# A change to a kernel

A Trainium2 kernel in raw Bass. Each change is traced through the code before it is run; then its result is given, and at the end why.

## The inputs

From the reference program:

~~~python
kernel_name = 'mk_gnn_resnorm_d4_gnn_r16_1fafc5'
~~~

The reference program's inputs, by name, type and shape:

~~~text
x: float32 [3125, 96]
src: int32 [53125]
dst: int32 [53125]
edge_attr_32: float32 [53125, 32]
L1_gnn_W1_msg: float32 [96, 96]
L1_gnn_W1_edge: float32 [32, 96]
L1_gnn_W1_root: float32 [96, 96]
L1_gnn_b1: float32 [96]
L1_gnn_W2_msg: float32 [96, 96]
L1_gnn_W2_edge: float32 [32, 96]
L1_gnn_W2_root: float32 [96, 96]
L1_gnn_b2: float32 [96]
L3_gnn_W1: float32 [96, 96]
L3_gnn_b1: float32 [96]
L3_gnn_gn_weight: float32 [96]
L3_gnn_gn_bias: float32 [96]
L3_gnn_gn_mean_scale: float32 [96]
L3_gnn_W2: float32 [96, 96]
L3_gnn_b2: float32 [96]
~~~

## The kernel

This version passes the check below. Parts that the changes do not touch are left out, as marked.

~~~python
import concourse.bass as bass
from concourse import mybir
from contextlib import ExitStack, contextmanager
F32 = mybir.dt.float32
F16 = mybir.dt.float16
BF16 = mybir.dt.bfloat16
I32 = mybir.dt.int32
ALU = mybir.AluOpType
ACT = mybir.ActivationFunctionType
X_AXIS = mybir.AxisListType.X
N, F, DE, E = 3125, 96, 32, 53125
P = 125
T = N // P
C = E // P
SRC_MID = N // 2
# ... lines 16 to 20 left out
W = 25
S = P // W
NW = N // W
WK = -(-E // (NW * K))
WIN = WK * K
HOTW = T * W + 1
ATW = N + 3
BLK = 4
BANK = 512
G = 5
GE = G * P
HB = 5
# ... lines 33 to 36 left out
    def __call__(self, ins):
        self.n += 1
        ins.then_inc(self.sem, 1)
        self.eng.wait_ge(self.sem, self.n)
@contextmanager
def phase_semaphores(nc):
    made = []
    def sem(name):
        made.append(nc.alloc_semaphore(name=name))
        return made[-1]
    yield sem
    nc.clear_and_free_semaphores(made)
    nc.all_engine_barrier()
def build(nc, x, src, dst, src_cols, ea_t, w, out):
    top = ExitStack()
    with top:
        def keep(name, shape, dt):
            return top.enter_context(nc.sbuf_tensor(name, shape, dt))
        def sem(name):
            return top.enter_context(nc.semaphore(name))
        at = keep("counts", [P, T, ATW], F16)
        ident = keep("ident", [128, 128], F32)
        ident16 = keep("ident16", [P, P], F16)
        dinv = keep("dinv", [P, T], F32)
        dinv_lo = keep("dinv_lo", [P, T], F32)
        dsqrt = keep("dsqrt", [P, T], F32)
        has_in = keep("has_in", [P, T], F32)
        end_idx = keep("end_idx", [P, T], I32)
        start_f = keep("start_f", [1, T], F32)
        ev_d = nc.dram_tensor("edge_values", (E + WIN, 3), F32).ap()
# ... lines 67 to 73 stand in the diff
                   root_d=root_d, scan_d=scan_d, w=w)
        xs = keep("x_state", [P, T, F], F32)
        ctx["deg"] = keep("deg", [P, T], F32)
        ctx["x_loaded"] = x_loaded = sem("x_loaded")
        build_counts(ctx, src, dst, xs, x)
        degrees(ctx)
        with ExitStack() as st:
            hs = hop_state(ctx, st, "l0")
            hops(ctx, "l0", hs, xs, 1.0, 0.0, 0, 2, norm=xs)
        with ExitStack() as st:
            y1 = st.enter_context(nc.sbuf_tensor("y1", [P, T, 2 * F], F16))
            node_product(ctx, "c1w", xs, "W1_msg", "W1_root", "b1", y16=y1)
            edge_conv(ctx, "c1", src_cols, ea_t, "W1_edge", y1)
        with ExitStack() as st:
            y2 = st.enter_context(nc.sbuf_tensor("y2", [P, T, 2 * F], F16))
            with ExitStack() as s2:
                c1 = s2.enter_context(nc.sbuf_tensor("c1", [P, T, F], F32))
                conv_result(ctx, "c1r", c1, None)
                node_product(ctx, "c2w", c1, "W2_msg", "W2_root", "b2", y16=y2)
            edge_conv(ctx, "c2", src_cols, ea_t, "W2_edge", y2)
        with ExitStack() as st:
            c2 = st.enter_context(nc.sbuf_tensor("c2", [P, T, F], F32))
            conv_result(ctx, "c2r", c2, xs)
        with ExitStack() as st:
            hs = hop_state(ctx, st, "l2")
            h = hs["uf"]
            hops(ctx, "l2", hs, xs, 0.9, 0.1, 7, 2, norm=xs)
            node_product(ctx, "g1w", xs, "g_W1", hs=hs)
            hops(ctx, "g1", hs, h, 1.0, 0.0, 0, 1, bias="g_b1")
            node_product(ctx, "g2w", h, "g_W2", hs=hs, graph_norm=True)
            hops(ctx, "g2", hs, h, 1.0, 0.0, 0, 1, bias="g_b2", norm=xs, out=out)
def bc(ap, n):
    return ap.unsqueeze(2).to_broadcast([ap.shape[0], ap.shape[1], n])
def node_view(dram):
    return dram.rearrange("(t p) f -> p t f", p=P)
def build_counts(c, src, dst, xs, x):
    nc = c["nc"]
    with ExitStack() as st:
# ... lines 112 to 118 stand in the diff
            table_rounds(c, s1, s1.enter_context(phase_semaphores(nc)), tab)
def edge_values(c, st, src, dst, tab, xs, x):
    nc, sem, ident = c["nc"], c["sem"], c["ident"]
    def sb(name, shape, dt):
        return st.enter_context(nc.sbuf_tensor(name, shape, dt))
    di, si, pv = sb("di", [P, C], I32), sb("si", [P, C], I32), sb("pv", [P, 1], I32)
    ev = sb("ev", [P, C, 3], F32)
    dstf, srcf, pvf = sb("dstf", [P, C], F32), sb("srcf", [P, C], F32), sb("pvf", [P, 1], F32)
    tile16, sub16 = sb("tile16", [P, C], F16), sb("sub16", [P, C], F16)
    tmp, neq = sb("tmp", [P, C], F32), sb("neq", [P, C], F32)
    mask, src16 = sb("mask", [P, C], BF16), sb("src16", [P, C], F16)
    pidx, fidx = sb("pidx", [K, 1], F32), sb("fidx", [K, K], F32)
    i25 = sb("i25", [P, T], F16)
    flat = c["at"][:, :, :].rearrange("p t d -> p (t d)")
    hot_t = flat[:, 0:C * T].rearrange("p (c t) -> p c t", t=T)
    hot_s = flat[:, C * T + 1:C * (T + S) + 1].rearrange("p (c s) -> p c s", s=S)
    same = sb("same", [P, G, S], F32)
    part, pair = sb("part", [P, G], F32), sb("pair", [P, G, S], F32)
    blk, tl, bin_no = sb("blk", [P, 1], F32), sb("tl", [P, 1], F32), sb("bin_no", [P, S], F32)
    before = sb("before", [P, S, NW], F32)
    hist = sb("hist", [P, S], F32)
    pad = sb("pad", [K, 3 * WK], F32)
    count, most = sb("count", [1, NW], F32), sb("most", [1, 1], F32)
    ps = st.enter_context(nc.psum_tensor("hist_ps", [128, BANK], F32))
    ps2 = st.enter_context(nc.psum_tensor("start_ps", [128, BANK], F32))
    s_dst, s_src, s_prev, s_iota, s_ch = (sem(f"k_{n}") for n in ("dst", "src", "prev", "iota", "chain"))
    s_ev, s_mask, s_hot, s_hist, s_part, s_start, s_store = (
        sem(f"k_{n}") for n in ("ev", "mask", "hot", "hist", "part", "start", "store"))
    dst_v, src_v = (a.rearrange("(p c) -> p c", p=P) for a in (dst, src))
    ev_flat = c["ev_d"].rearrange("e a -> (e a)")
    with nc.Block() as block:
        @block.sync
        def _(sp):
            sp.dma_start(di[:, :], dst_v).then_inc(s_dst, 16)
            sp.dma_start(si[:, :], src_v).then_inc(s_src, 16)
            sp.dma_start(xs[:, :, :], node_view(x)).then_inc(c["x_loaded"], 16)
# ... lines 155 to 163 left out
        def _(act):
            act.wait_ge(s_iota, 1)
            with nc.allow_non_contiguous_dma(reason="the last dst of each partition, single values"):
# ... lines 167 to 169 left out
        def _(pool):
# ... lines 171 to 177 left out
            pool.iota(tab["iota"][:, :], pattern=[[1, HOTW]], base=0, channel_multiplier=0,
                      allow_small_or_imprecise_dtypes=True).then_inc(s_iota, 1)
            pool.iota(tab["wbase"][:, :], pattern=[[W, NW]], base=0, channel_multiplier=0,
                      allow_small_or_imprecise_dtypes=True).then_inc(s_iota, 1)
        @block.vector
        def _(v):
            ch = Chain(v, s_ch)
            def tile_of(out, a, size):
                ch(v.tensor_scalar(out, a, float(size // 2), 1.0 / size, ALU.subtract, ALU.mult))
                ch(v.tensor_scalar(out, out, MAGIC, MAGIC, ALU.add, ALU.subtract))
            v.memset(pad[:, :], -1.0)
            v.memset(tab["start"][:, NW:NW + 1], float(E))
# ... lines 190 to 192 left out
            ch(v.scalar_tensor_tensor(tl[:, :], blk[:, :], -float(T), pidx[0:P, :], ALU.mult, ALU.add))
            for b in range(G):
                v.tensor_scalar(same[:, b, :], blk[:, :].to_broadcast([P, S]), float(b), None, ALU.is_equal)
                v.tensor_scalar(bin_no[:, b:b + 1], tl[:, :], float(S), float(b), ALU.mult, ALU.add)
            ch(v.memset(part[:, :], 0.0))
            for b in range(S):
                v.tensor_scalar(before[:, b, :], fidx[0:P, 0:NW], bin_no[:, b:b + 1], None, ALU.is_gt)
            v.wait_ge(s_dst, 16)
            ch(v.tensor_copy(dstf[:, :], di[:, :]))
            tile_of(tmp[:, :], dstf[:, :], P)
            ch(v.tensor_copy(tile16[:, :], tmp[:, :]))
            v.tensor_tensor(hot_t[:, :, :], bc(tile16[:, :], T), i25[:, :].unsqueeze(1).to_broadcast([P, C, T]), ALU.is_equal)
            ch(v.scalar_tensor_tensor(tmp[:, :], tmp[:, :], -float(P), dstf[:, :], ALU.mult, ALU.add))
            tile_of(tmp[:, :], tmp[:, :], W)
            ch(v.tensor_copy(sub16[:, :], tmp[:, :]))
            v.tensor_tensor(hot_s[:, :, :], bc(sub16[:, :], S), i25[:, 0:S].unsqueeze(1).to_broadcast([P, C, S]),
                            ALU.is_equal).then_inc(s_hot, 1)
            v.wait_ge(s_src, 16)
            v.tensor_copy(ev[:, :, 2], dstf[:, :])
            ch(v.tensor_copy(srcf[:, :], si[:, :]))
            v.tensor_scalar(src16[:, :], srcf[:, :], float(SRC_MID), None, ALU.subtract)
            tile_of(tmp[:, :], srcf[:, :], P)
            v.scalar_tensor_tensor(ev[:, :, 1], tmp[:, :], -float(P), srcf[:, :], ALU.mult, ALU.add)
            v.scalar_tensor_tensor(ev[:, :, 0], tmp[:, :], float(W), dstf[:, :], ALU.mult, ALU.add).then_inc(s_ev, 1)
            v.wait_ge(s_hist, 1)
            ch(v.tensor_tensor(pair[:, :, :], ps[0:P, 0:G * S].rearrange("p (b s) -> p b s", s=S), same[:, :, :], ALU.mult))
            v.reduce_sum(hist[:, :], pair[:, :, :].rearrange("p b s -> p s b"), X_AXIS).then_inc(s_part, 1)
            v.wait_ge(s_start, 1)
            v.tensor_copy(tab["start_i"][:, :], ps2[0:1, 0:NW])
            ch(v.tensor_copy(tab["start"][:, 0:NW], ps2[0:1, 0:NW]))
            ch(v.tensor_tensor(count[:, :], tab["start"][:, 1:NW + 1], tab["start"][:, 0:NW], ALU.subtract))
# ... lines 224 to 233 stand in the diff
            v.tensor_tensor(neq[:, 1:C], dstf[:, 1:C], dstf[:, 0:C - 1], ALU.not_equal)
            ch(v.tensor_tensor(neq[:, 0:1], dstf[:, 0:1], pvf[:, :], ALU.not_equal))
            v.tensor_scalar(mask[:, :], neq[:, :], NEG, None, ALU.mult).then_inc(s_mask, 1)
        @block.tensor
        def _(pe):
            pe.wait_ge(s_hot, 1)
            for g in range(C // G):
                last = pe.matmul(ps[0:P, 0:G * S], hot_t[:, g * G:(g + 1) * G, :].rearrange("p c t -> p (c t)"),
                                 hot_s[:, g * G:(g + 1) * G, :].rearrange("p c s -> p (c s)"),
                                 start=(g == 0), stop=(g == C // G - 1))
            last.then_inc(s_hist, 1)
            pe.wait_ge(s_part, 1)
            for b in range(S):
                last = pe.matmul(ps2[0:1, 0:NW], hist[:, b:b + 1], before[:, b, :], start=(b == 0), stop=(b == S - 1))
            last.then_inc(s_start, 1)
def table_rounds(c, st, sem, tab):
    nc, at, iota, wbase, start_i = c["nc"], c["at"], tab["iota"], tab["wbase"], tab["start_i"]
    def sb(name, shape, dt):
        return st.enter_context(nc.sbuf_tensor(name, shape, dt))
    hot = sb("hot", [K, S, WK, HOTW], F16)
    low = sb("low_hot", [K, S, WK, 128], F16)
    win = sb("win", [K, NW, WK, 3], F32)
    key, lkey = sb("key", [K, S, WK], F32), sb("low_key", [K, S, WK], F32)
    key_n, far, out_by = (sb(n, [K, S, WK], F32) for n in ("key_next", "far", "out_by"))
    ones = sb("deg_ones", [P, 2], F16)
    ps = st.enter_context(nc.psum_tensor("count_ps", [128, 3, 2, BANK], F32))
    ps_deg = st.enter_context(nc.psum_tensor("deg_ps", [128, BANK], F32))
    s_gate, s_step, s_key, s_low, s_hot, s_bank, s_flush, s_one, s_deg = (
        sem(f"t_{n}") for n in ("gate", "step", "key", "low", "hot", "bank", "flush", "one", "deg"))
    s_win = [sem(f"t_win{q}") for q in range(S)]
    slot = [q % 3 for q in range(S)]
    ago = [2, 2, 3, 3, 3]
    FIRST = BLK * P
    POOL_WINDOW = 2
    STEPS = 5
    def pieces(w_slot):
        for b, (lo, hi) in enumerate(((0, FIRST // W), (FIRST // W, T))):
            yield slice(lo, hi), ps[0:P, w_slot, b, 0:(hi - lo) * W].rearrange("p (h d) -> p h d", d=W)
    def products(pe, w_slot, lows, hots):
        for k in range(WK):
            for b, (lo, hi) in enumerate(((0, FIRST), (FIRST, T * W))):
# ... lines 275 to 280 stand in the diff
        yield (lambda: v.tensor_tensor(k_out, edges[0], base, ALU.subtract),
               lambda: v.tensor_tensor(tmp, edges[2], base, ALU.subtract))
        yield (lambda: v.tensor_scalar(l_out, tmp, float(W - 1), None, ALU.subtract),)
        yield (lambda: v.scalar_tensor_tensor(tmp, tmp, -1.0, l_out, ALU.mult, ALU.max),)
        yield (lambda: v.tensor_scalar(tmp, tmp, 0.0, 1.0, ALU.max, ALU.min),)
        yield (lambda: v.scalar_tensor_tensor(l_out, tmp, 128.0, edges[1], ALU.mult, ALU.add),)
    with nc.Block() as block:
        def load(eng, q, n):
            first = eng.value_load(start_i[0:1, bass.ds(n, 1)], min_val=0, max_val=E)
            eng.dma_start(win[:, bass.ds(n, 1), :, :].rearrange("p o k a -> p (o k a)"),
                          edges_from(first)).then_inc(s_win[q], 16)
        def load_next(eng, q, t):
            eng.wait_ge(s_win[q], 16 * t)
            eng.sem_inc(s_gate, 1)
            load(eng, q, t * S + q)
        @block.sync
        def _(sp):
            mine = [q for q in range(S) if q != POOL_WINDOW]
            for q in mine:
                load(sp, q, q)
            with sp.Fori(1, T) as t:
                for q in mine:
                    load_next(sp, q, t)
        @block.gpsimd
        def _(pool):
            pool.sem_inc(s_bank, S)
            pool.sem_inc(s_flush, S)
            load(pool, POOL_WINDOW, POOL_WINDOW)
            def tile(t, more):
                if more:
                    load_next(pool, POOL_WINDOW, t + 1)
                for q in range(S):
                    pool.wait_ge(s_bank, S * t + q + 1)
                    pool.wait_ge(s_key, t + 1)
                    pool.tensor_tensor(low[:, q, :, :], iota[:, 0:128].unsqueeze(1).to_broadcast([K, WK, 128]),
                                       bc(lkey[:, q, :], 128), ALU.subtract).then_inc(s_low, 1)
            with pool.Fori(0, T - 1) as t:
                tile(t, True)
            tile(T - 1, False)
# ... lines 320 to 325 stand in the diff
            def step(now, n):
                for make in now:
                    last = make()
                last.then_inc(s_step, 1)
                return n
            def tile(t, more):
                v.wait_ge(s_step, STEPS * t + STEPS)
                v.wait_ge(s_low, S * t + 1)
                v.wait_ge(s_hot, S * t + 1)
                v.tensor_copy(lkey[:, :, :], out_by[:, :, :])
                v.tensor_copy(key[:, :, :], key_n[:, :, :]).then_inc(s_key, 1)
                v.wait_ge(s_key, t + 1)
                nxt = steps_of(t + 1) if more else None
                for q in range(S):
                    v.wait_ge(s_bank, S * t + q + 1)
                    for k in range(WK):
                        last = v.tensor_scalar(hot[:, q, k, :], iota[:, :], key[:, q, k:k + 1], None, ALU.is_equal)
                    v.wait_ge(s_low, S * t + q + 2)
                    v.tensor_scalar(low[:, q, :, :], low[:, q, :, :], 0.0, None, ALU.is_equal).then_inc(s_hot, 1)
                    if more:
                        if q == 0:
                            for r in range(S):
                                v.wait_ge(s_win[r], 16 * t + 32)
                        v.wait_ge(s_step, STEPS * (t + 1) + q)
                        step(next(nxt), None)
            v.sem_inc(s_low, 1)
            v.sem_inc(s_hot, 1)
            for r in range(S):
                v.wait_ge(s_win[r], 16)
            for i, now in enumerate(steps_of(0)):
                if i:
                    v.wait_ge(s_step, i)
                step(now, None)
            with v.Fori(0, T - 1) as t:
                tile(t, True)
# ... lines 361 to 372 stand in the diff
                for q in range(S):
                    n = t * S + q
                    act.wait_ge(s_bank, n + (S + 1))
                    for i, (tiles, counts) in enumerate(pieces(slot[q])):
                        last = act.copy(at[:, tiles, bass.ds(n * W, W)], counts)
                    last.then_inc(s_flush, 1)
    s_round, s_load, s_do, s_hot2, s_bank2, s_added, s_whole = (
        sem(f"r_{n}") for n in ("round", "load", "do", "hot", "bank", "added", "whole"))
    further, start = tab["further"], tab["start"]
    def rounds_and_windows(eng, on_round, on_window):
        n_round = eng.value_load(further[0:1, 0:1], min_val=1, max_val=E // WIN)
        n_window = eng.value_load(further[0:1, 1:2], min_val=1, max_val=NW)
        with eng.Fori(0, n_round) as r:
            on_round(r)
            with eng.Fori(0, n_window) as n:
                on_window(n, r * NW + n)
    with nc.Block() as block:
        @block.sync
        def _(sp):
            def on_round(r):
                sp.wait_ge(s_round, 2 * r + 2)
                sp.sem_inc(s_gate, 1)
            def on_window(n, m):
                sp.wait_ge(s_added, m + 1)
                sp.sem_inc(s_gate, 1)
                first = sp.value_load(start_i[0:1, bass.ds(n, 1)], min_val=0, max_val=E)
                sp.dma_start(win[:, 0, :, :].rearrange("p k a -> p (k a)"), edges_from(first)).then_inc(s_load, 16)
# ... lines 400 to 406 stand in the diff
            def on_round(r):
                v.tensor_scalar(start[:, 0:NW], start[:, 0:NW], float(WIN), float(E), ALU.add, ALU.min).then_inc(s_round, 1)
                v.wait_ge(s_round, 2 * r + 1)
                v.tensor_copy(start_i[:, :], start[:, 0:NW]).then_inc(s_round, 1)
            def on_window(n, m):
                edges = [win[:, 0:1, :, a] for a in range(3)]
                base = bc(wbase[:, bass.ds(n, 1)], WK)
                v.wait_ge(s_load, 16 * m + 16)
                for i, now in enumerate(key_steps(v, edges, base, key[:, 0:1, :], lkey[:, 0:1, :], far[:, 0:1, :])):
                    for make in now:
                        last = make()
                    last.then_inc(s_do, 1)
                    v.wait_ge(s_do, m * STEPS + (i + 1))
                for k in range(WK):
                    v.tensor_scalar(low[:, 0, k, :], iota[:, 0:128], lkey[:, 0, k:k + 1], None, ALU.is_equal)
                    last = v.tensor_scalar(hot[:, 0, k, :], iota[:, :], key[:, 0, k:k + 1], None, ALU.is_equal)
                last.then_inc(s_hot2, 1)
                v.wait_ge(s_bank2, m + 1)
                for tiles, counts in pieces(0):
                    to = at[:, tiles, bass.ds(n * W, W)]
                    last = v.tensor_tensor(to, to, counts, ALU.add)
                last.then_inc(s_added, 1)
                v.wait_ge(s_added, m + 2)
            rounds_and_windows(v, on_round, on_window)
            v.sem_inc(s_whole, 1)
            v.wait_ge(s_deg, 1)
            v.tensor_copy(c["deg"][:, :], ps_deg[0:P, 0:T])
        @block.tensor
        def _(pe):
            def on_window(n, m):
# ... lines 437 to 449 stand in the diff
        def sb(name, shape, dt):
            return st.enter_context(nc.sbuf_tensor(name, shape, dt))
        deg = c["deg"]
        tri, pidx, fidx = sb("tri", [P, P], F32), sb("d_pidx", [P, 1], F32), sb("d_fidx", [P, P], F32)
        one_row = sb("one_row", [1, P], F32)
        loops, y, e, root = (sb(f"d_{n}", [P, T], F32) for n in ("loops", "y", "e", "root"))
        ps2 = st.enter_context(nc.psum_tensor("end_ps", [128, BANK], F32))
        s_tri, s_sq, s_ch, s_end, s_iota, s_root = (sem(f"d_{n}") for n in ("tri", "sq", "chain", "end", "iota", "root"))
        with nc.Block() as block:
            @block.gpsimd
            def _(pool):
                pool.iota(pidx[:, :], pattern=[[0, 1]], base=0, channel_multiplier=1,
                          allow_small_or_imprecise_dtypes=True).then_inc(s_iota, 1)
                pool.iota(fidx[:, :], pattern=[[1, P]], base=0, channel_multiplier=0,
                          allow_small_or_imprecise_dtypes=True).then_inc(s_iota, 1)
            @block.tensor
            def _(pe):
                pe.wait_ge(s_tri, 1)
                pe.matmul(ps2[0:P, 0:T], tri[:, :], deg[:, :], start=True, stop=False)
                pe.matmul(ps2[0:P, 0:T], one_row[:, :], c["start_f"][:, :], start=False, stop=True).then_inc(s_end, 1)
            @block.scalar
            def _(act):
                act.wait_ge(s_sq, 1)
                act.activation(root[:, :], loops[:, :], ACT.Sqrt).then_inc(s_root, 1)
            @block.vector
            def _(v):
                ch = Chain(v, s_ch)
                v.memset(one_row[:, :], 1.0)
                v.wait_ge(s_iota, 2)
                v.tensor_scalar(tri[:, :], fidx[:, :], pidx[:, :], None, ALU.is_ge).then_inc(s_tri, 1)
                v.tensor_scalar(c["has_in"][:, :], deg[:, :], 1.0, None, ALU.min)
                v.tensor_scalar(loops[:, :], deg[:, :], 1.0, None, ALU.add).then_inc(s_sq, 1)
                v.wait_ge(s_sq, 1)
                flat = at[:, :, :].rearrange("p t d -> p (t d)")
                for k in range(T):
                    a = flat[:, k * (ATW + P):k * (ATW + P) + P]
                    v.tensor_tensor(a, a, ident[0:P, 0:P], ALU.add)
                v.wait_ge(s_root, 1)
                ch(v.reciprocal(y[:, :], root[:, :]))
                ch(v.tensor_tensor(e[:, :], y[:, :], y[:, :], ALU.mult))
                ch(v.tensor_tensor(e[:, :], e[:, :], loops[:, :], ALU.mult))
                ch(v.tensor_scalar(e[:, :], e[:, :], -0.5, 1.5, ALU.mult, ALU.add))
                ch(v.tensor_tensor(c["dinv"][:, :], y[:, :], e[:, :], ALU.mult))
                v.tensor_scalar(c["dinv_lo"][:, :], c["dinv"][:, :], LO, None, ALU.mult)
                v.tensor_copy(c["ident16"][:, :], ident[0:P, 0:P])
                v.scalar_tensor_tensor(c["dsqrt"][:, :], loops[:, :], 1.0 / LO, c["dinv"][:, :], ALU.mult, ALU.mult)
# ... lines 496 to 500 left out
def hop_state(c, st, tag):
    nc = c["nc"]
    def sb(name, shape, dt):
        return st.enter_context(nc.sbuf_tensor(f"{tag}_{name}", shape, dt))
    wide = sb("wide", [P, N], F32)
# ... lines 506 to 508 left out
class RowNorm:
    def __init__(self, c, st, tag, xs, sq, n=G):
# ... lines 511 to 513 left out
        self.mean, self.var, self.y, self.e = (
            st.enter_context(nc.sbuf_tensor(f"{tag}_{k}", [P, n], F32)) for k in ("mean", "var", "y", "e"))
        self.s_mid, self.s_sq, self.s_var, self.s_root = (c["sem"](f"{tag}_{k}") for k in ("mid", "sq", "var", "root"))
        self.groups = 0
    def vector(self, v, ch, g, h):
# ... lines 519 to 521 left out
        ch(v.tensor_tensor(x, x, h, ALU.add))
        ch(v.reduce_sum(mean, x, X_AXIS))
        ch(v.tensor_scalar(mean, mean, 1.0 / F, None, ALU.mult))
# ... lines 525 to 527 left out
        v.tensor_scalar(var, var, 1.0 / F, EPS, ALU.mult, ALU.add).then_inc(self.s_var, 1)
# ... lines 529 to 531 left out
        return v.tensor_tensor(x, x, bc(y, F), ALU.mult)
# ... lines 533 to 537 left out
def newton(v, ch, y, e, d):
    ch(v.tensor_tensor(e, y, y, ALU.mult))
    ch(v.tensor_tensor(e, e, d, ALU.mult))
    ch(v.tensor_scalar(e, e, -0.5, 1.5, ALU.mult, ALU.add))
    ch(v.tensor_tensor(y, y, e, ALU.mult))
def hops(c, tag, h, x0, keep, teleport, pairs, tail, norm=None, bias=None, out=None):
    nc, sem, at = c["nc"], c["sem"], c["at"]
    u, uf, xa, clo, cf, cl = (h[n] for n in ("u", "uf", "xa", "clo", "cf", "cl"))
    NG = T // G
    with ExitStack() as st:
        ps = st.enter_context(nc.psum_tensor(f"{tag}_ps", [128, HB, BANK], F32))
        s_ch, s_pre, s_prehi, s_b = (sem(f"{tag}_{n}") for n in ("ch", "pre", "prehi", "b"))
# ... lines 550 to 553 left out
        def program(eng, one):
            if pairs:
                with eng.Fori(0, pairs) as i:
# ... lines 557 to 562 left out
        with nc.Block() as block:
# ... lines 564 to 567 left out
            def _(sp):
                if bias:
                    sp.dma_start(b_sb[:, :], row_vector(c, bias, P)).then_inc(s_b, 16)
                if out is not None:
                    for g in range(NG):
                        sp.wait_ge(s_out, g + 1)
                        sp.dma_start(node_view(out)[:, g * G:(g + 1) * G, :], norm[:, g * G:(g + 1) * G, :]).then_inc(s_stored, 16)
                    sp.wait_ge(s_stored, 16 * NG)
            @block.tensor
            def _(pe):
                def one(hop, t, n, last_hop):
                    pe.wait_ge(s_w, n)
                    for k in range(T):
                        if t == 0:
                            pe.wait_ge(s_u, n + k)
                        last = pe.matmul(ps[:, t % HB, 0:2 * F], at[:, k, t * P:t * P + 128], u[hop][:, k, :],
                                         start=(k == 0), stop=(k == T - 1))
                    last.then_inc(s_pe, 1)
# ... lines 586 to 605 left out
            def _(v):
                ch = Chain(v, s_ch)
                dinv = c["dinv"]
                ch(v.scalar_tensor_tensor(cf[:, :], dinv[:, :], LO * keep, dinv[:, :], ALU.mult, ALU.mult))
                ch(v.tensor_scalar(cl[:, :], cf[:, :], 1.0 / LO, None, ALU.mult))
                for g in range(NG):
                    gs = slice(g * G, (g + 1) * G)
                    v.tensor_tensor(uf[:, gs, :], x0[:, gs, :], bc(c["dinv_lo"][:, gs], F), ALU.mult).then_inc(s_pre, 1)
                for g in range(NG):
                    gs = slice(g * G, (g + 1) * G)
                    v.wait_ge(s_prehi, 2 * g + 1)
                    v.scalar_tensor_tensor(u[0][:, gs, F:2 * F], u[0][:, gs, 0:F], -LO, uf[:, gs, :],
                                           ALU.mult, ALU.add).then_inc(s_u, G)
# ... lines 619 to 621 left out
                def finish(g):
                    gs = slice(g * G, (g + 1) * G)
                    ch(v.tensor_tensor(uf[:, gs, :], uf[:, gs, :], bc(c["dsqrt"][:, gs], F), ALU.mult))
                    if bias:
                        ch(v.tensor_tensor(uf[:, gs, :], uf[:, gs, :], b_sb[:, :].unsqueeze(1).to_broadcast([P, G, F]), ALU.add))
                    if rn:
                        rn.vector(v, ch, g, uf[:, gs, :]).then_inc(s_out, 1)
                def one(hop, t, n, last_hop):
                    b = t % HB
                    v.wait_ge(s_clo, n)
                    v.scalar_tensor_tensor(uf[:, t, :], ps[0:P, b, 0:F], cf[:, t:t + 1], clo[:, b, :],
                                           ALU.mult, ALU.add).then_inc(s_w, 1)
                    v.wait_ge(s_w, n + HB)
                    v.tensor_tensor(uf[:, t, :], uf[:, t, :], xa[:, t, :], ALU.add).then_inc(s_uf, 1)
                    if not last_hop:
                        v.wait_ge(s_hi, n)
                        v.scalar_tensor_tensor(u[(hop + 1) % 2][:, t, F:2 * F], u[(hop + 1) % 2][:, t, 0:F], -LO,
                                               uf[:, t, :], ALU.mult, ALU.add).then_inc(s_u, 1)
# ... lines 640 to 643 left out
def node_product(c, tag, xs, w1, w2=None, bias=None, hs=None, graph_norm=False, y16=None):
# ... lines 645 to 648 left out
    batches = [range(i, min(i + per, T)) for i in range(0, T, per)]
    kk = F + 1 if w2 else F
    with ExitStack() as st:
        def sb(name, shape, dt=F32):
            return st.enter_context(nc.sbuf_tensor(f"{tag}_{name}", shape, dt))
        wc = sb("w", [kk, m])
        xt = sb("xt", [kk, N]) if w2 else hs["wide"][0:F, :]
        y = y16 if w2 else hs["uf"]
        root = sb("root", [P, T, F]) if w2 else None
        par = sb("par", [F, 3]) if graph_norm else None
        part = sb("part", [F, 2 * len(turns)]) if graph_norm else None
        col = sb("col", [F, 8]) if graph_norm else None
        junk = hs["u"][0] if graph_norm else None
        pt = st.enter_context(nc.psum_tensor(f"{tag}_pt", [128, 3, BANK], F32))
        py = st.enter_context(nc.psum_tensor(f"{tag}_py", [128, 4, BANK], F32))
        s_w, s_scaled, s_t, s_c, s_y, s_hi, s_o, s_st, s_ch, s_n, s_m = (
            sem(f"{tag}_{n}") for n in ("w", "scaled", "t", "c", "y", "hi", "o", "st", "ch", "n", "m"))
        n_w = 16 * (1 + 2 * bool(w2) + 3 * graph_norm)
        NT, NB = len(turns), len(batches)
        def of(r, width):
            b = r.start // per
            return py[0:P, b % 4, 0:len(r) * m].rearrange("p (t f) -> p t f", f=m)[:, :, width]
        with nc.Block() as block:
            @block.sync
            def _(sp):
                sp.dma_start(wc[0:F, 0:F], c["w"][w1]).then_inc(s_w, 16)
                if graph_norm:
                    with nc.allow_non_contiguous_dma(reason="vectors of F values, one to a partition"):
                        for i, name in enumerate(("gn_weight", "gn_bias", "gn_scale")):
                            sp.dma_start(par[:, i:i + 1], c["w"][name].rearrange("(f o) -> f o", o=1)).then_inc(s_w, 16)
# ... lines 679 to 691 stand in the diff
                    if i >= 3:
                        pe.wait_ge(s_c, i - 2)
                    for t in turns[i]:
                        last = pe.transpose(pt[0:F, i % 3, (t % BLK) * P:(t % BLK + 1) * P], xs[:, t, :], ident[0:P, 0:P])
                    last.then_inc(s_t, 1)
                for i in range(NT if graph_norm else 2):
                    turn(i)
                pe.wait_ge(s_w, n_w)
                if w2:
                    pe.wait_ge(s_scaled, 3)
                if graph_norm:
                    pe.wait_ge(s_n, NT + 1)
                done = NT if graph_norm else 2
                for b, r in enumerate(batches):
                    while done < NT and r.stop > (done - 1) * BLK:
                        turn(done)
                        done += 1
                    if not graph_norm:
                        pe.wait_ge(s_c, (r.stop - 1) // BLK + 1)
                    if b >= 4:
                        pe.wait_ge(s_o, b - 3)
                    for j, t in enumerate(r):
                        last = pe.matmul(py[0:P, b % 4, j * m:(j + 1) * m], xt[:, t * P:(t + 1) * P], wc[:, :],
                                         start=True, stop=True)
                    last.then_inc(s_y, 1)
            @block.scalar
            def _(act):
                def copy(i):
                    r = turns[i]
                    act.wait_ge(s_t, i + 1)
# ... lines 722 to 752 left out
            def _(v):
                ch = Chain(v, s_ch)
                if w2:
                    v.wait_ge(s_w, n_w)
                    v.tensor_scalar(wc[0:F, 0:F], wc[0:F, 0:F], YS, None, ALU.mult).then_inc(s_scaled, 1)
                if graph_norm:
# ... lines 759 to 761 left out
                    v.scalar_tensor_tensor(col[:, 0:1], col[:, 1:2], -1.0 / N, par[:, 2:3], ALU.mult, ALU.mult).then_inc(s_m, 1)
# ... lines 763 to 765 left out
                    ch(v.tensor_scalar(col[:, 1:2], col[:, 1:2], 1.0 / N, EPS, ALU.mult, ALU.add))
# ... lines 767 to 770 left out
                    ch(v.tensor_tensor(col[:, 4:5], col[:, 3:4], par[:, 0:1], ALU.mult))
                    v.scalar_tensor_tensor(col[:, 5:6], col[:, 0:1], col[:, 4:5], par[:, 1:2], ALU.mult, ALU.add).then_inc(s_m, 1)
                for b, r in enumerate(batches):
                    if w2:
                        v.wait_ge(s_hi, b + 1)
                        v.tensor_tensor(y[:, r.start:r.stop, F:m], of(r, slice(0, F)), y[:, r.start:r.stop, 0:F], ALU.subtract)
                        v.tensor_copy(root[:, r.start:r.stop, :], of(r, slice(F, m))).then_inc(s_o, 1)
# ... lines 778 to 780 left out
def edge_conv(c, tag, src_cols, ea_t, w_edge, y):
# ... lines 782 to 790 left out
    with ExitStack() as st:
        sem = st.enter_context(phase_semaphores(nc))
        def sb(name, shape, dt):
            return st.enter_context(nc.sbuf_tensor(f"{tag}_{name}", shape, dt))
        gat = sb("gathered", [P, (G - 1) * G + 1, 2 * F], F16)
        idx_all = sb("idx_all", [P, C + G * G], I32)
        idx = sb("idx", [P, G, G], I32)
# ... lines 798 to 806 left out
        tr = st.enter_context(nc.psum_tensor(f"{tag}_tr", [128, 2, BANK], F32))
# ... lines 808 to 811 left out
        s_ea, s_mk, s_st = ([sem(f"{tag}_{n}{k}") for k in range(3)] for n in ("ea", "mk", "st"))
# ... lines 813 to 819 left out
        with nc.Block() as block:
            @block.sync
            def _(sp):
                sp.dma_start(idx_all[:, 0:C], src_cols).then_inc(s_w, 16)
                sp.dma_start(we[F:128, :], c["w"][w_edge]).then_inc(s_w, 16)
                with sp.Fori(0, n_it) as i:
                    sp.wait_ge(s_oh, i * T + 1)
                    sp.sem_inc(s_gate, 1)
                    sp.dma_start(srcs[:, :], c["src_d"][:, bass.ds(i * (G * GE) + HOT_G * GE, HE)].to_broadcast([P, HE])).then_inc(s_srcs, 16)
                    for q in range(G):
# ... lines 830 to 833 left out
                        sp.dma_start(comb[F:128, k, :], ea_t[:, bass.ds(n * GE, GE)]).then_inc(s_ea[k], 16)
                        sp.wait_ge(s_scan, n + (G + 1 - ago3[q]))
                        sp.sem_inc(s_gate, 1)
                        sp.dma_start(mk[:, k, :], c["mask_d"][:, bass.ds(n * GE, GE)].to_broadcast([F, GE])).then_inc(s_mk[k], 16)
            @block.gpsimd
            def _(pool):
# ... lines 840 to 843 left out
                for s in s_st:
# ... lines 845 to 847 left out
                with pool.Fori(0, n_it) as i:
                    for q in range(G):
# ... lines 850 to 853 left out
                        for j in gathered_by(q):
                            pool.indirect_dma_start(
                                out=gat[:, q * G + j if q < HOT_G else q * G, :], out_offset=None, in_=c["y_d"],
                                in_offset=bass.IndirectOffsetOnAxis(ap=idx[:, q, j:j + 1], axis=0),
                            ).then_inc(s_gat[q], 16)
            @block.tensor
            def _(pe):
                def messages(i, q):
# ... lines 862 to 869 left out
                    for j in gathered_by(q):
# ... lines 871 to 873 left out
                        last = pe.matmul(to, row[:, F:2 * F], ident16[:, :], start=False, stop=(j >= BLK - 1))
                    last.then_inc(s_msg, 1)
# ... lines 876 to 882 left out
                def turn_back(i, q):
# ... lines 884 to 886 left out
                    for j in range(G):
                        last = pe.transpose(tr[0:P, slot[q], j * F:(j + 1) * F], comb[0:F, slot3[q], j * P:(j + 1) * P],
                                            ident[0:F, 0:F])
                    last.then_inc(s_tr, 1)
                pe.wait_ge(s_w, 33)
                with pe.Fori(0, n_it) as i:
# ... lines 893 to 900 left out
            def _(v):
# ... lines 902 to 905 left out
                v.tensor_scalar(we[F:128, :], we[F:128, :], YS, None, ALU.mult).then_inc(s_w, 1)
# ... lines 907 to 914 left out
                with v.Fori(0, n_it) as i:
                    for q in range(G):
# ... lines 917 to 924 left out
                        v.tensor_tensor_scan(comb[0:F, k, 0:HE], mk[:, k, 0:HE], bank_a(q)[:, 0:HE],
                                             comb[0:F, slot3[(q - 1) % G], GE - 1:GE], ALU.add, ALU.max).then_inc(s_half, 1)
                        v.wait_ge(s_half, n + 1)
                        v.tensor_tensor_scan(comb[0:F, k, HE:GE], mk[:, k, HE:GE], msg[0:F, slot[q], 1, 0:P],
                                             comb[0:F, k, HE - 1:HE], ALU.add, ALU.max).then_inc(s_scan, 1)
                        v.tensor_copy(idx[:, q, :], idx_all[:, bass.ds((n + G) * G, G)]).then_inc(s_idx, 1)
            @block.scalar
            def _(act):
                with act.Fori(0, n_it) as i:
                    for q in range(G):
                        n = i * G + q
                        k = slot3[q]
                        act.wait_ge(s_st[k], 16 * nth_use(i, q) + 16)
                        act.wait_ge(s_tr, n + (G + 1))
                        act.activation(back[:, k, :], tr[0:P, slot[q], 0:G * F], ACT.Copy, scale=1.0 / YS).then_inc(s_back, 1)
                        act.wait_ge(s_back, n + (G + 1))
                        act.dma_start(scan_v[bass.ds(n, 1), :, :, :].rearrange("o p j f -> (o p) j f"),
                                      back[:, k, :].rearrange("p (j f) -> p j f", f=F)).then_inc(s_st[k], 16)
                for k in range(3):
                    act.wait_ge(s_st[k], 16 * uses[k] * n_it + 16)
def conv_result(c, tag, res, norm):
    nc, sem = c["nc"], c["sem"]
    with ExitStack() as st:
        root = st.enter_context(nc.sbuf_tensor(f"{tag}_root", [P, T, F], F32))
        s_g = [sem(f"{tag}_g{g}") for g in range(T // G)]
        s_r, s_ch = sem(f"{tag}_r"), sem(f"{tag}_ch")
        rn = None
        if norm is not None:
            sq = st.enter_context(nc.sbuf_tensor(f"{tag}_sq", [P, G, F], F32))
            rn = RowNorm(c, st, f"{tag}_n", norm, sq[:, :, :])
        with nc.Block() as block:
            @block.gpsimd
            def _(pool):
                for t in range(T):
                    pool.indirect_dma_start(out=res[:, t, :], out_offset=None, in_=c["scan_d"],
                                            in_offset=bass.IndirectOffsetOnAxis(ap=c["end_idx"][:, t:t + 1], axis=0),
# ... lines 961 to 967 stand in the diff
                    for g in range(T // G):
                        rn.scalar(act, g)
            @block.vector
            def _(v):
                ch = Chain(v, s_ch)
                v.wait_ge(s_r, 16)
                for g in range(T // G):
                    gs = slice(g * G, (g + 1) * G)
                    v.wait_ge(s_g[g], 16 * G)
                    ch(v.tensor_tensor(res[:, gs, :], res[:, gs, :], bc(c["has_in"][:, gs], F), ALU.mult))
                    ch(v.tensor_tensor(root[:, gs, :], root[:, gs, :], res[:, gs, :], ALU.add))
                    ch(v.scalar_tensor_tensor(res[:, gs, :], root[:, gs, :], 0.01, root[:, gs, :], ALU.mult, ALU.max))
                    if rn:
                        rn.vector(v, ch, g, res[:, gs, :])
_WEIGHTS = {"W1_msg": "L1_gnn_W1_msg", "W1_edge": "L1_gnn_W1_edge", "W1_root": "L1_gnn_W1_root", "b1": "L1_gnn_b1",
            "W2_msg": "L1_gnn_W2_msg", "W2_edge": "L1_gnn_W2_edge", "W2_root": "L1_gnn_W2_root", "b2": "L1_gnn_b2",
            "g_W1": "L3_gnn_W1", "g_b1": "L3_gnn_b1", "gn_weight": "L3_gnn_gn_weight", "gn_bias": "L3_gnn_gn_bias",
            "gn_scale": "L3_gnn_gn_mean_scale", "g_W2": "L3_gnn_W2", "g_b2": "L3_gnn_b2"}
def kernel(**inputs):
    import numpy as np
    import concourse.bacc as bacc
    from concourse.bass_utils import run_bass_kernel_spmd
    nc = bacc.Bacc("TRN2", target_bir_lowering=False, num_devices=1)
    src = np.asarray(inputs["src"])
    arrays = {
        "x": np.ascontiguousarray(inputs["x"]),
        "src": np.ascontiguousarray(src),
        "dst": np.ascontiguousarray(inputs["dst"]),
        "src_cols": np.ascontiguousarray(src.reshape(C, P).T),
# ... lines 997 to 1000 left out
    aps = {n: nc.dram_tensor("in_" + n, a.shape, mybir.dt.from_np(a.dtype), kind="ExternalInput").ap()
           for n, a in arrays.items()}
    out = nc.dram_tensor("out_x", (N, F), F32, kind="ExternalOutput").ap()
# ... lines 1004 to 1006 left out
~~~

## The check

Each version is built for the chip and then run in the instruction-level simulator with its race detector on. The run must end, and the outputs must be finite and agree with the reference within bounds. A version can fail by a data race, a semaphore race, a deadlock, NaN or inf, wrong values, a read of memory that it has not written, or a refusal by the build. The simulator fills memory that was never written with NaN and refuses most reads of bytes that still belong to an earlier tile. The race detector takes semaphore waits and drains, with what follows from them, as order. Queue order serves between TensorE's matmuls and transposes, except in the row-tile case below; on another engine it does not order a compute instruction's write after an earlier compute instruction's read, whatever the distance. It also counts as data races, when nothing orders them, two engines on one PSUM bank and 32-partition quadrant, reads included; two matmuls from different row tiles of one tiling mode into one bank and quadrant; and two Pool instructions in which different Q7 cores both read or both write the same 16 partitions, the cores being counted from each operand's start partition. A wait on an engine's compute instruction covers its earlier compute instructions. Most reads of SBUF or PSUM bytes last written under another tensor's name are refused, padding included.

## Change 1, to the kernel above

~~~diff
--- before.py
+++ after.py
@@ -67,7 +67,7 @@
         mask_d = nc.dram_tensor("segment_mask", (1, E), BF16).ap()
         src_d = nc.dram_tensor("sources", (1, E), F16).ap()
         y_d = nc.dram_tensor("messages", (N, 2 * F), F16).ap()
-        root_d = nc.dram_tensor("root_parked", (N, F), F32).ap()
+        root_d = nc.dram_tensor("root_parked", (P, T, F), F32).ap()
         scan_d = nc.dram_tensor("running_max", (E, F), F32).ap()
         ctx = dict(nc=nc, src_d=src_d, sem=sem, at=at, ident=ident, ident16=ident16, dinv=dinv, dinv_lo=dinv_lo, dsqrt=dsqrt, has_in=has_in,
                    end_idx=end_idx, start_f=start_f, ev_d=ev_d, mask_d=mask_d, y_d=y_d,
@@ -112,7 +112,7 @@
         def sb(name, shape, dt):
             return st.enter_context(nc.sbuf_tensor(name, shape, dt))
         tab = dict(iota=sb("iota", [K, HOTW], F16), wbase=sb("wbase", [K, NW], F32), start_i=sb("start_i", [1, NW], I32),
-                   start=sb("start", [1, NW + 1], F32), further=sb("further", [1, 2], I32))
+                   start=sb("start", [1, NW + 1], F32), further=sb("further", [1, 3], I32))
         with ExitStack() as s1:
             edge_values(c, s1, src, dst, tab, xs, x)
         with ExitStack() as s1:
@@ -224,10 +224,11 @@
             ch(v.reduce_max(most[:, :], count[:, :], X_AXIS))
             ch(v.tensor_scalar(most[:, :], most[:, :], 1.0 + (WIN - 1) / 2.0, 1.0 / WIN, ALU.subtract, ALU.mult))
             ch(v.tensor_scalar(most[:, :], most[:, :], MAGIC, MAGIC, ALU.add, ALU.subtract))
-            ch(v.tensor_scalar(count[:, 1:2], most[:, :], 1.0, float(NW - 1), ALU.min, ALU.mult))
-            ch(v.tensor_scalar(count[:, 1:2], count[:, 1:2], 1.0, None, ALU.add))
-            ch(v.tensor_scalar(count[:, 0:1], most[:, :], 1.0, None, ALU.max))
-            v.tensor_copy(tab["further"][:, :], count[:, 0:2])
+            v.tensor_scalar(count[:, 0:1], most[:, :], 1.0, None, ALU.max)
+            v.tensor_scalar(count[:, 1:2], most[:, :], 1.0, float(NW - 1), ALU.min, ALU.mult)
+            ch(v.tensor_scalar(count[:, 2:3], most[:, :], 1.0, float(T - 2), ALU.min, ALU.mult))
+            ch(v.tensor_scalar(count[:, 1:3], count[:, 1:3], 1.0, None, ALU.add))
+            v.tensor_copy(tab["further"][:, :], count[:, 0:3])
             v.tensor_copy(c["start_f"][:, :], ps2[0:1, 0:NW].rearrange("o (t s) -> o t s", s=S)[:, :, 0])
             v.wait_ge(s_prev, 16)
             ch(v.tensor_copy(pvf[:, :], pv[:, :]))
@@ -275,6 +276,11 @@
                 last = pe.matmul(ps[:, w_slot, b, 0:hi - lo], lows[:, k, :], hots[:, k, lo:hi],
                                  start=(k == 0), stop=(k == WK - 1))
         return last
+    def degrees_of(pe, t):
+        for k in range(T):
+            last = pe.matmul(ps_deg[:, bass.ds(t, 1)], at[:, k, bass.ds(t * P, 128)], ones[:, 0:1],
+                             start=(k == 0), stop=(k == T - 1))
+        return last
     def edges_from(first):
         return c["ev_d"][bass.ds(first, WIN), :].rearrange("(p k) a -> p (k a)", p=K)
     def key_steps(v, edges, base, k_out, l_out, tmp):
@@ -320,6 +326,8 @@
         @block.vector
         def _(v):
             v.memset(at[:, :, N:ATW], 0.0)
+            v.memset(at[:, :, 0:N].rearrange("p k (t d) -> p k t d", d=P)[:, :, :, 0:128 - P], 0.0)
+            v.memset(ones[:, :], 1.0).then_inc(s_one, 1)
             def steps_of(t):
                 edges = [win[:, bass.ds(t * S, S), :, a] for a in range(3)]
                 return key_steps(v, edges, bc(wbase[:, bass.ds(t * S, S)], WK), key_n[:, :, :], out_by[:, :, :], far[:, :, :])
@@ -361,12 +369,15 @@
             tile(T - 1, False)
         @block.tensor
         def _(pe):
+            pe.wait_ge(s_one, 1)
             with pe.Fori(0, T) as t:
                 for q in range(S):
                     n = t * S + q
                     pe.wait_ge(s_flush, n + (S + 1 - ago[q]))
                     pe.wait_ge(s_hot, n + 2)
                     products(pe, slot[q], low[:, q, :, :], hot[:, q, :, :]).then_inc(s_bank, 1)
+                pe.wait_ge(s_flush, t * S + 2 * S)
+                degrees_of(pe, t)
         @block.scalar
         def _(act):
             with act.Fori(0, T) as t:
@@ -400,7 +411,6 @@
             rounds_and_windows(sp, on_round, on_window)
         @block.gpsimd
         def _(pool):
-            pool.memset(ones[:, :], 1.0).then_inc(s_one, 1)
             pool.sem_inc(s_added, 1)
         @block.vector
         def _(v):
@@ -437,13 +447,11 @@
                 pe.wait_ge(s_hot2, m + 1)
                 products(pe, 0, low[:, 0, :, :], hot[:, 0, :, :]).then_inc(s_bank2, 1)
             rounds_and_windows(pe, lambda r: None, on_window)
-            pe.wait_ge(s_one, 1)
+            n_tile = pe.value_load(further[0:1, 2:3], min_val=1, max_val=T - 1)
             pe.wait_ge(s_whole, 1)
-            for t in range(T):
-                for k in range(T):
-                    last = pe.matmul(ps_deg[:, t:t + 1], at[:, k, t * P:t * P + 128], ones[:, 0:1],
-                                     start=(k == 0), stop=(k == T - 1))
-            last.then_inc(s_deg, 1)
+            with pe.Fori(0, n_tile) as t:
+                degrees_of(pe, t)
+            degrees_of(pe, T - 1).then_inc(s_deg, 1)
 def degrees(c):
     nc, sem, at, ident = c["nc"], c["sem"], c["at"], c["ident"]
     with ExitStack() as st:
@@ -679,13 +687,13 @@
                 if w2:
                     sp.dma_start(wc[0:F, F:m], c["w"][w2]).then_inc(s_w, 16)
                     sp.dma_start(wc[F:kk, F:m], c["w"][bias].rearrange("(o f) -> o f", o=1)).then_inc(s_w, 16)
-                    yv, rv = node_view(c["y_d"]), node_view(c["root_d"])
+                    yv, rv = node_view(c["y_d"]), c["root_d"]
                     cuts = [0, 8, 16, 24, T]
                     for a, b in zip(cuts, cuts[1:]):
                         sp.wait_ge(s_o, -(-b // per))
                         sp.dma_start(yv[:, a:b, :], y[:, a:b, :]).then_inc(s_st, 16)
-                    sp.dma_start(rv, root[:, :, :]).then_inc(s_st, 16)
-                    sp.wait_ge(s_st, 16 * len(cuts))
+                        sp.dma_start(rv[:, a:b, :], root[:, a:b, :]).then_inc(s_st, 16)
+                    sp.wait_ge(s_st, 32 * (len(cuts) - 1))
             @block.tensor
             def _(pe):
                 def turn(i):
@@ -961,7 +969,7 @@
                                             ).then_inc(s_g[t // G], 16)
             @block.sync
             def _(sp):
-                sp.dma_start(root[:, :, :], node_view(c["root_d"])).then_inc(s_r, 16)
+                sp.dma_start(root[:, :, :], c["root_d"]).then_inc(s_r, 16)
             @block.scalar
             def _(act):
                 if rn:
~~~

### Trace

**Step 1. Hunks in order.**
- `root_d` becomes DRAM `(P, T, F)`.
- `further` grows from `[1, 2]` to `[1, 3]` I32.
- `count[:, 0:3]` is filled by reordered vector ops, with fewer `ch` calls.
- New `degrees_of(pe, t)`: 25 matmuls into `ps_deg[:, t]`, reading `at` and `ones`.
- Table block, vector: a memset of the first three columns of every node tile of `at`, and a memset of `ones` with `s_one`.
- Table block, PE: a wait on `s_one`, and per tile a wait on `s_flush` followed by `degrees_of`.
- Rounds block: Pool loses its `ones` memset; PE loads `n_tile`, recomputes that many tiles, then tile T-1, and increments `s_deg`.
- `node_product`: root is stored in four cuts, with a new final count on `s_st`.
- `conv_result`: root is loaded in the new layout.

**Step 2. The `further` arithmetic.** T = 25, C = 425, S = 5, NW = 125. Are the unchained writes ordered? `count[:, 0:1]` and `count[:, 1:2]` are plain, and `count[:, 2:3]` goes through `ch`, which waits on its completion. A wait on a compute instruction covers the earlier compute instructions of its engine, so all three have landed before `count[:, 1:3]` is read. The earlier reader of `count`, `reduce_max`, was chained, so no overwrite races with it. The next add is chained before `tensor_copy` to `further`.

Values: with `most` = 0 they are 1, 0·124+1 = 1, 0·23+1 = 1. With `most` ≥ 1 they are `most`, 125, 24. The PE load has `min_val=1, max_val=T - 1`, which is 24, so both values fit.

**Step 3. Is the set of recomputed tiles enough?** With `most` = 0 the rounds block still runs one round and one window, n = 0, and touches columns 0..24, inside tile 0. `n_tile` = 1 recomputes tile 0, and tile 24 is always redone. Tiles 1..23 keep the table block's sums over columns that nothing changed. With `most` ≥ 1 all 125 windows may change, and the loop covers tiles 0..23 plus 24. Both cases cover every change.

**Step 4. Flush counts.** Pool adds S = 5 to `s_flush`, and ACT adds one per window. After window n = 5t+4 the value is 5 + 5t + 5 = 5t+10, which is `t * S + 2 * S`.
- t = 0 waits for 10, hence windows 0..4.
- t = 12 waits for 70, hence window 64.
- t = 24 waits for 130, the last window, 124.

Can the value be reached without those flushes? At t = 0 it needs Pool's five and all five ACT increments. ACT cannot run beyond window 5t+4, because window 5t+5 needs `s_bank` from products that PE issues after the wait. Each count therefore has one meaning.

**Step 5. Does the wait close a cycle?** ACT waits only on `s_bank`, at n+6: Pool's 5 plus products 0..n. PE has issued all five products of tile t before the new wait. Vector and Pool wait for bank counts of earlier products and never for the degree matmuls. The leading `s_one` wait is met by a vector memset that precedes any vector wait in the block. No cycle appears. The following tile's flush waits, n+4 or n+3, are already met.

**Step 6. The 128-column read crosses into the next tile.** `at[:, k, bass.ds(t * P, 128)]` at t = 0 takes columns 0..127, and 125..127 belong to tile 1, whose window 5 is not yet flushed. Are they written? The memset writes columns 125t..125t+2 for every t and k on all 125 partitions. At t = 24 the read is 3000..3127, ending exactly at ATW = 3128, and `at[:, :, N:ATW]` is zeroed by the older memset. PE's `s_one` wait is on the third memset, so it covers both.

Can ACT overwrite columns 125..127 while PE reads them? ACT's copy of window 5 waits `s_bank` ≥ 11, which is product 5, issued by PE after `degrees_of(0)`. The Trainium skill's TensorE page says matmuls start and complete in program order, and a wait on product 5 covers the matmuls before it. ACT's write is also ordered after the memset, because PE passed `s_one` before any product. The extra columns feed only output partitions 125..127, and the reader takes `ps_deg[0:P, 0:T]`.

**Step 7. PSUM.** `ps` is 3·2 = 6 banks and `ps_deg` a seventh, unchanged in size. Does `start=(k == 0)` for column t damage column t-1? The skill's PSUM page states that the first flag clears written bits over the bank and quadrants, not data. Groups are issued one after another, and products go to other banks, so no half-finished group loses its bits. Recomputing column 0 in the rounds block overwrites it first, then accumulates. No ACT or vector access to the `ps_deg` bank exists until `v.wait_ge(s_deg, 1)`. Contraction is 125 partitions for every one of these matmuls, from partition 0, so no differing row tile appears. Output width is one fp32 column, within a bank at t = 0..24.

**Step 8. Operand legality.** `ones` and `at` are both F16 SBUF, as in the removed loop. The register offset of `at` is a multiple of its element size. `bass.ds` with a Python integer (`degrees_of(pe, T - 1)`) matches `load(sp, q, q)`. The memset pattern is partition plus 25 × 25 × 3, three free dimensions, with strides 3128, 125 and 1, and no later dimension crosses partitions.

**Step 9. Block boundary.** The last `degrees_of` of the table block has no increment. Vector in the rounds block writes `at`, whose columns those matmuls read. The two lie in different `nc.Block()`s. ACT's last flush, followed by vector's read of `at` in the next block, and the unsignalled `further` copy, followed by loads, rest on the same boundary. Within the rounds block, PE waits `s_whole`, raised after vector's final `s_added` wait, so the second degree pass sees finished adds. `ones` is written once, earlier. Pool's removed memset leaves only the removed `s_one` wait behind it, and `s_added` still gets its one.

**Step 10. Root stores.** Does a root cut leave before it is written? `s_o` is incremented by the root copy itself. The cut waits `-(-b // per)`, the number of batches reaching tile b, so root tiles a..b-1 are complete, and the y subtraction precedes on the same engine. Final count: four cuts × two DMAs × 16 = 128, and `32 * (len(cuts) - 1)` = 128. It is the full total, so completion order among the DMAs does not matter.

The store writes `rv[:, a:b, :]` over 0..25, and the load reads the whole `(P, T, F)` in the same order as `root`. The second `node_product` overwrites `root_d` after `conv_result`'s vector waited `s_r` 16. Left-out lines are not seen to use `root_d`.

**Step 11. Weighing.** No fault was found. The riskiest new access is the three-column overhang read by `degrees_of` against ACT's flush of the next tile. It is closed by `act.wait_ge(s_bank, n + (S + 1))` together with `pe.wait_ge(s_one, 1)`. A remaining risk is the builder's handling of register-addressed weights. The forecast is a pass.

Verdict before the run: it passes the check (chance of passing: 87 in 100).

### Result

The version passed the check.

## Why change 1 passed

A near version read memory that it had not written, or went out of bounds:

~~~text
RuntimeError: Attempt to read data for sbuf tensor counts (id: 6) accessed memory that's partially uninitialized
~~~

From that version to this one:

~~~diff
--- before.py
+++ after.py
@@ -327,4 +327,5 @@
         def _(v):
             v.memset(at[:, :, N:ATW], 0.0)
+            v.memset(at[:, :, 0:N].rearrange("p k (t d) -> p k t d", d=P)[:, :, :, 0:128 - P], 0.0)
             v.memset(ones[:, :], 1.0).then_inc(s_one, 1)
             def steps_of(t):
~~~

The riskiest access is the operand `at[:, k, bass.ds(t * P, 128)]`, which `degrees_of` now reads inside the table loop. It takes 128 columns although a node tile has P = 125. At t = 0 it covers columns 0..127, and columns 125..127 belong to window 5. Window 5 cannot be flushed yet, because its product comes later on PE. The removed loop read the same width, but only after `pe.wait_ge(s_whole, 1)`, when all windows had been flushed.

The added memset over `[:, :, :, 0:128 - P]` writes the first three columns of every tile. The following memset of `ones` raises `s_one`, and `pe.wait_ge(s_one, 1)` orders PE after both. The zeros reach only output rows 125..127, which `ps_deg[0:P, 0:T]` leaves out.

The near version lacks only that memset, and its message names the tensor `counts` as partially uninitialized. The message does not name the instruction; the t = 0 read is the likely one. Tile 24 ends at column 3127 and needs only the older memset of `N:ATW`.

The deciding rule is the check's: memory must be written before it is read.

On a chip. No chip run of this version is shown, and a pass in the simulator leaves that open.

The trace in hindsight. The forecast was right. Step 6 decided it: it found the three-column overhang, the memset that fills it and the wait that orders the read. Step 5 is false where it says the next tile's flush waits "are already met". After `degrees_of(t)` the guaranteed value is 5t+10. Windows 5t+5, 5t+6 and 5t+7 need 5t+9, 5t+10 and 5t+10, but 5t+8 and 5t+9 need 5t+11 and 5t+12. Those two wait for flushes of windows 5t+5 and 5t+6, whose products PE has already issued, so no cycle arises. Step 9 rested on the unprinted ordering of the `nc.Block()` boundary, and step 10 on unseen uses of `root_d`. The pass settles the register-addressed weight operand for the build and simulator only.

To carry over. When a padded, wider-than-tile read moves ahead of the writes of the next tile, check who has written the overhanging columns by the first trip and which wait orders that write before the read.
